# A change to a kernel

A Trainium2 kernel in raw Bass. Each change is traced through the code before it is run; then its result is given, and at the end why.

## The inputs

From the reference program:

~~~python
kernel_name = 'mk_recurrent_d2_jaxref_r8_5f2796'
~~~

The reference program's inputs, by name, type and shape:

~~~text
L0_attn_x: float32 [8, 512, 128]
L0_attn_down_w: float32 [128, 64]
L0_attn_down_b: float32 [64]
L0_attn_up_w: float32 [64, 128]
L0_attn_up_b: float32 [128]
L0_attn_norm1_w: float32 [64]
L0_attn_norm2_w: float32 [128]
L0_attn_qkv1_w: float32 [32, 96]
L0_attn_qkv1_b: float32 [96]
L0_attn_proj1_w: float32 [32, 32]
L0_attn_proj1_b: float32 [32]
L0_attn_rpb1: float32 [19, 8]
L0_attn_qkv2_w: float32 [32, 96]
L0_attn_qkv2_b: float32 [96]
L0_attn_proj2_w: float32 [32, 32]
L0_attn_proj2_b: float32 [32]
L0_attn_rpb2: float32 [39, 8]
L0_attn_ffn_w1: float32 [128, 256]
L0_attn_ffn_b1: float32 [256]
L0_attn_ffn_w2: float32 [256, 128]
L0_attn_ffn_b2: float32 [128]
L0_ffn_gate_w: float32 [8, 128]
L0_ffn_gate_b: float32 [8]
L0_ffn_w1: float32 [8, 256, 128]
L0_ffn_b1: float32 [8, 256]
L0_ffn_w3: float32 [8, 256, 128]
L0_ffn_b3: float32 [8, 256]
L0_ffn_w2: float32 [8, 128, 128]
L0_ffn_b2: float32 [8, 128]
L0_ffn_sw1: float32 [256, 128]
L0_ffn_sb1: float32 [256]
L0_ffn_sw3: float32 [256, 128]
L0_ffn_sb3: float32 [256]
L0_ffn_sw2: float32 [128, 128]
L0_ffn_sb2: float32 [128]
L1_attn_wq: float32 [128, 128]
L1_attn_wk: float32 [128, 128]
L1_attn_wv: float32 [128, 128]
L1_attn_wo: float32 [128, 128]
L1_attn_pope_bias: float32 [16, 8]
L1_ffn_ln_weight: float32 [128]
L1_ffn_router_w: float32 [128, 8]
L1_ffn_w1: float32 [8, 128, 352]
L1_ffn_w3: float32 [8, 128, 352]
L1_ffn_w2: float32 [8, 352, 128]
~~~

## The kernel

This version passes the check below. Parts that the changes do not touch are left out, as marked.

~~~python
from contextlib import ExitStack
import numpy as np
import concourse.bass as bass
from concourse import mybir
F32 = mybir.dt.float32
F32R = mybir.dt.float32r
I32 = mybir.dt.int32
ALU = mybir.AluOpType
ACT = mybir.ActivationFunctionType
AX = mybir.AxisListType
B, T, D = 8, 512, 128
NT = T // 128
TILES = B * NT
E = 8
WIN = (10, 20)
SHIFT = (5, 10)
NWIN = (13, 7)
GRP = (WIN[0] * NWIN[0], WIN[1] * NWIN[1])
PADT = 520
XIT_W = SHIFT[1] + 4 * GRP[1]
GROUPS = 3
QK_AT = {5: 0, 7: 1, 9: 2}
PIECES = {"mul0": [(0, 6), (6, 13)], "mul1": [(w, w + 1) for w in range(NWIN[1])]}
PIECE_AT = {"mul0": 17, "mul1": 17.5}
SPREAD = 0.3
LESS_AT, EXP_AT, SUM_AT, EVEN_AT, SPREAD_AT, OUT_AT = 11.5, 12, 13, 13.5, 14, 20
FRONT = 21
EARLY = 2
GD = 64 + E
CELL = WIN[1] ** 2
TURN0 = 3
S_AT = (0, NWIN[0] * WIN[0] ** 2)
S_W = S_AT[1] + NWIN[1] * WIN[1] ** 2
BLK = 512
NBLK = (2 * B * T + E * (BLK - 1)) // BLK
SLOTS = NBLK * BLK
PASSES = B + NBLK
WB_W = 4 * 128 + 4 + 128
LIMIT, ALPHA = 7.0, 1.702
H1, HD1 = 16, 8
FF = 352
FCH = [(0, 128), (128, 128), (256, 96)]
NCH = len(FCH)
PARTS = NBLK * NCH
V_W = H1 * (HD1 + 1) + 32 - (HD1 + 1)
SROWS = 48
MROW = 62
UNITS = 2 * B
STEPS = 32
TAIL_AT = {0: 0, 1: 1, 2: 2, 4: 3, 5: 4, 6: 5, 7: 6, 8: 7}
ROUTE_PARTS = 7
LEAD = 20
STEP1 = 6
ROUTE_AT = 7 * STEP1 + 8
SEND_AT = ROUTE_AT + ROUTE_PARTS + 1
BLOCKS_AT = SEND_AT + 72
MOVED = {'POOL': {('window', 11): 0.1, 'send': -5.1, ('tail', 2): 1.0, ('qk', 6): -0.6, 'sub1': -1, ('qk', 5): -1, 'split': 3.5, 'mul0': 0.3, ('qk', 2): 1.3, ('less', 0): 1.1, 'mul1': -1.1, ('tail', 3): 0.1, ('even', 0): -0.9, ('less', 1): -1.3}, 'DVE': {('less', 0): 0.9, ('even', 0): 0.6, ('even', 1): 0.3, ('tail', 1): 0.7, 'yev': 1.4, ('window', 14): -1.5, ('qk', 9): 1.5, ('window', 18): 0.1, ('qk', 6): 0.4, ('window', 11): 1.0, ('qk', 8): 0.1, ('qk', 7): 0.3, ('window', 20): -0.6, 'clip': 0.1, 'act': 0.4, ('window', 13): 0.6, ('window', 10): -0.5, ('window', 7): -0.4, 'mul0': 1.5, ('qk', 0): 1.5, ('qk', 2): -0.3, ('less', 1): -1}, 'PE': {'down_e': 1.7, ('tail', 6): -1, ('window', 10): 1.5, ('tail', 7): -0.8, ('window', 8): 0.8, 'sorted': -3.0, ('tail', 1): -0.6, ('tail', 0): -0.7, ('tail', 4): 0.5, ('pair', 1): 1, ('window', 4): -0.4, ('window', 3): -0.1, ('window', 6): 0.1}, 'ACT': {('tail', 6): -1, ('tail', 2): 0.3, ('window', 3): 0.8, 'split': -2.3, 'sorted': -2.6, ('window', 12): 0.4, 'silu': 1, ('gate', 0): -0.4, ('tail', 5): -0.5, ('tail', 0): -0.6, ('tail', 4): -0.3}, 'plan': {'period': 9, 'step': 3, 'start': 1}, 'SP': {('window', 14): 2.1, ('pair', 0): 2.2, 'yev': 5.5, 'split': 5.4}}
def plan0(engine):
    out = []
    for s in range(B + 4):
        for what, b in (("stats", s), ("norm", s - 1), ("down", s - 2), ("raw", s - 3), ("squares", s - 3), ("xi", s - 4)):
            if 0 <= b < B:
                out.append((what, b))
    out.append(("ready",))
    period, step, start = (MOVED["plan"][w] for w in ("period", "step", "start"))
    moved, timed = MOVED.get(engine, {}), []
    def put(at, *items):
        for item in items:
            kind = item[0::2] if item[0] in ("window", "qk", "tail", "pair", "gate", "less", "even") else item[0]
            timed.append((at + moved.get(kind, 0), item))
    for b in range(B):
        for n in range(FRONT):
            put(period * b + n, ("window", b, n))
            if n in QK_AT:
                put(period * b + n, ("qk", b, QK_AT[n]))
        for n, k in TAIL_AT.items():
            put(period * b + FRONT + n, ("tail", b, k))
        put(period * b + 9, ("split", b))
        for r in (1, 0):
            put(period * b + LESS_AT, ("less", b, r))
            put(period * b + EVEN_AT, ("even", b, r))
        for what, at in PIECE_AT.items():
            for n in range(len(PIECES[what])):
                put(period * b + at + SPREAD * n, (what, b, n))
    for n in range(ROUTE_PARTS):
        put(n, ("route", n))
    for g in range(TILES):
        put(ROUTE_PARTS + 1 + g // 2, ("send", g))
    put(ROUTE_PARTS + 20, ("trig",))
    for k in range(PASSES):
        at = start + step * k
        if k >= B:
            put(at - 1, ("sorted", k))
# ... lines 94 to 98 left out
    return out + [item for _, item in sorted(timed, key=lambda t: t[0])]
MOVED1 = {'DVE': {'norm_first': -1.8, 'hilo': 2.2, 'mix1': 1.1, 'sum_first': -3.1, 'mix_first': -3.0, 'stats_first': -2.5, 'mag_first': -1, 'hilo_first': -0.9, 'mag': 0.2, 'sum': 3, 'logitsev': 1.5, 'minus': 0.7, 'mix': -1.5, 'mix1_first': -5, 'max_first': -3.5, 'norm': -0.7}, 'POOL': {'stats_first': -0.5, 'mag': 1.3, 'hilo_first': -0.6, 'hilo': -0.4, 'get1': -0.9, 'send_first': 1, 'get_first': -2.9, 'send': -1.4, 'get': 0.1}, 'ACT': {'qkev_first': 0.7, 'sum1': 2.0, 'sum_first': -2.2, 'ln': 0.5, 'vev_first': 0.9, 'ln_first': -1.5, 'exp_first': 0.4, 'sum': 1.5, 'oe': 0.1, 'sum1_first': 2, 'route': 0.1}, 'PE': {'qk_first': 0.6, 'max_first': -0.4, 'norm': -1.9, 'turn': 0.1, 'logits_first': 0.1, 'route': 1, 'v_first': 0.3, 'qk': 0.6}, 'SP': {'mix1_first': 2.3, 'minus_first': 4.5, 'stack_first': -1.5, 'mix1': 2.6, 'minus': 3.4, 'stack': -1}}
def plan1(engine):
    count = LEAD + 16 * UNITS + 20
    slots = [[] for _ in range(count)]
    def put(slot, *items):
        slots[slot] += items
    def embed(at, b):
        for n, par in enumerate((2, 3, 0, 1)):
            put(at + n, ("qk", b, par), ("qkev", b, par))
        for n, which in enumerate((1, 0)):
            put(at + 4 + n, ("exp", b, which))
            put(at + 6 + n, ("ln", b, which))
        put(at + 8, ("mag", b))
        put(at + 10, ("hilo", b))
    for b in range(1, B):
        at = 1 if b == 1 else STEP1 * b - 1
# ... lines 116 to 147 left out
        at = max(BLOCKS_AT + 1 + 8 * b, LEAD + 32 * b + 41)
# ... lines 149 to 170 left out
def blocks_plan():
# ... lines 172 to 189 left out
    return out
def turns0(plan):
    uses = []
    for what, *a in plan:
        if what == "norm":
            uses.append(("xnt", a[0]))
        elif (what, *a) == ("route", 4):
            uses.append(("prefix",))
        elif what == "sorted":
            uses.append(("xs", a[0]))
        elif what == "tail" and a[1] not in (2, 3):
            uses.append((("proj", "up", None, None, "h", "ffn1a", "ffn1b", "ffn2")[a[1]], a[0]))
    return {use: n for n, use in enumerate(uses)}
def turns1(plan):
    uses = []
    for what, *a in plan:
        if what == "norm":
            uses.append(("xnt", a[0]))
        elif (what, *a) == ("route", 4):
            uses.append(("prefix",))
        elif what == "out":
            uses.append(("ott", a[0]))
        elif what in ("logits", "qk", "v", "turn", "oq", "wo", "xs") and (what, a[0]) != ("qk", 0):
            uses.append((what, *a))
    return {use: n for n, use in enumerate(uses)}
SIGNALS = {
# ... lines 216 to 221 left out
    "GpSimd":
        "prod rstd xi rstd0 x1_b split_lo pstep wsub weven wpv0 wpv1 rstd1 emb_k emb_q lo init_p",
    "VectorE":
        "init_v stats xn xi_raw prod_v wsub_v weven_v wpv0_v wpv1_v S_sb wmax0 wmax1 wsum wout0 wout1 "
        "lsub hot eb pos gw gused lused gg lc a yev x1 h0 s_done gsum x0 step "
        "stats1 xn1 h lsub1 hot1 eb1 pos1 gw1 emb_q0 hi lo0 mx m2 fused ot gsum1 out",
    "the last reader of a shared bank":
        "aux_free one_free",
    "DMA":
        "x_in0 x_in1 x_in2 x_in3 w_a w_b w_c zero0 zero1 sent wb0 wb1 wb2 wb3 xs0 xs1 sto0 sto1 yg0 yg1 "
        "wide0 wide1 staged split_out sent1 wh0 wh1 wd0 wd1 xs1_0 xs1_1 sto1_0 sto1_1 ygf "
        "stk0 stk1 stk2 mst0 mst1 mst2 ones stored",
}
def build(nc, A):
    ctx = ExitStack()
    with ctx:
        sem = {n: ctx.enter_context(nc.semaphore(n)) for n in " ".join(SIGNALS.values()).split()}
        def sb(name, shape, dt=F32, where=ctx):
            return where.enter_context(nc.sbuf_tensor(name, shape, dt))
        XS0D = nc.dram_tensor("XS0D", (SLOTS, D), F32, kind="Internal").ap()
        XS1D = nc.dram_tensor("XS1D", (SLOTS, D), F32, kind="Internal").ap()
        Y0D = nc.dram_tensor("Y0D", (SLOTS, D), F32, kind="Internal").ap()
        Y1D = nc.dram_tensor("Y1D", (SLOTS, D), F32, kind="Internal").ap()
        W1SD = nc.dram_tensor("W1SD", (E, 128, 4 * FF), F32, kind="Internal").ap()
        blocks = lambda d: d.rearrange("(j p t) d -> j p t d", p=128, t=NT)
        X = sb("X", [128, TILES, 128])
        XN = sb("XN", [128, TILES, 128])
        XNT = sb("XNT", [128, B, T])
        IDENT = sb("IDENT", [128, 128])
        ONES = sb("ONES", [128, 128])
        BELOW = sb("BELOW", [128, 128])
        COUNT = sb("COUNT", [128, E + NBLK])
        REV = sb("REV", [128, E])
        NHALF = sb("NHALF", [128, TILES])
        LNW = sb("LNW", [128, 1])
        ROUTW = sb("ROUTW", [128, E])
        WATT = sb("WATT", [128, 6, 128])
        TRIG = sb("TRIG", [128, 4, T])
        POPEB = sb("POPEB", [128, 2])
        PB = sb("PB", [128, 5, 2])
        STAT = sb("STAT", [128, 2, NT, 6])
        MV = sb("MV", [128, TILES, 2])
        VAR = sb("VAR", [128, TILES])
        SCALES = sb("SCALES", [128, 2, TILES])
        RAT = sb("RAT", [128, TILES])
        RS = sb("RS", [128, 4, TILES])
        CNT = sb("CNT", [128, 4, E])
        CMP = sb("CMP", [128, E, E])
        EBC = sb("EBC", [1, NBLK, E])
        EBS = sb("EBS", [1, NBLK])
        EB = [sb(f"EB{n}", [1, NBLK], I32) for n in range(2)]
        POS = [sb(f"POS{n}", [128, 2, TILES], I32) for n in range(2)]
        GW = [sb(f"GW{n}", [128, 2, TILES]) for n in range(2)]
        with ExitStack() as one:
            def sb0(name, shape, dt=F32):
                return sb(name, shape, dt, one)
            HEADSUM = sb0("HEADSUM", [128, 32])
            DOWN = sb0("DOWN", [128, GD])
            DOWNB = sb0("DOWNB", [128, GD])
            N1W = sb0("N1W", [64, 1])
            N2W = sb0("N2W", [128, 1])
            WQKV = sb0("WQKV", [64, 2, 96])
            QKVB = sb0("QKVB", [128, 2, 3])
            PROJ = sb0("PROJ", [128, 2, 4, 32])
            PROJB = sb0("PROJB", [64, 1])
            UPW = sb0("UPW", [65, 128])
            FB2 = sb0("FB2", [128, 128])
            SB2 = sb0("SB2", [128, 128])
            RPB = [sb0(f"RPB{r}", [128, 2 * WIN[r] - 1]) for r in range(2)]
            BIAS = [sb0(f"BIAS{r}", [128, WIN[r], WIN[r]]) for r in range(2)]
            LAST = [sb0(f"LAST{r}", [128, (4, 1)[r], WIN[r], WIN[r]]) for r in range(2)]
# ... lines 293 to 295 left out
            GATEB = sb0("GATEB", [128, E])
            WS0 = sb0("WS0", [128, WB_W])
            WB = sb0("WB", [128, 4, WB_W])
            B2 = sb0("B2", [128, 4, 128])
            ZERO = sb0("ZERO", [128, 512])
            XS = sb0("XS", [128, 2, NT, 128])
            XST = sb0("XST", [128, 2, T])
            AA = sb0("AA", [128, 2, T])
            H3 = sb0("H3", [128, 2, T])
            UL = sb0("UL", [128, 2, 2, T])
            YE = sb0("YE", [128, 2, NT, 128])
            XIR = sb0("XIR", [128, TILES, GD])
            SQ = sb0("SQ", [128, NT])
            SQX = sb0("SQX", [128, TILES])
            RSTD = sb0("RSTD", [128, 2, NT])
            RSTDX = sb0("RSTDX", [128, TILES])
            XIT = sb0("XIT", [64, XIT_W])
            QKV = [sb0(f"QKV{r}", [128, 3, 3, GRP[r]]) for r in range(2)]
            G = sb0("G", [128, 4, CELL])
            WD = sb0("WD", [128, 2, GROUPS, CELL])
            WM = sb0("WM", [128, 2, 40])
            WS = sb0("WS", [128, S_W])
            WO = [sb0(f"WO{r}", [128, GRP[r]]) for r in range(2)]
            PPT = sb0("PPT", [65, T])
            X1 = sb0("X1", [128, NT, 128])
            H = sb0("H", [128, NT, 128])
            HT = sb0("HT", [128, T])
            GL = sb0("GL", [128, 2, T])
            RT0 = sb0("RT0", [128, 10, TILES, E])
            STAGE = sb0("STAGE", [128, 2, FF])
            SPH = sb0("SPH", [128, 2, FF], F32R)
            SPL = sb0("SPL", [128, 2, FF], F32R)
        def sb1(name, shape, dt=F32, where=ctx):
            return sb(name, shape, dt, where)
        QS = sb1("QS", [128, 3, 4, T], F32R)
        KS = sb1("KS", [128, 3, 4, T], F32R)
        V = sb1("V", [128, 2, NT, V_W])
        MAG = sb1("MAG", [128, 4, T])
        EH = sb1("EH", [128, 4, T])
        P = sb1("P", [128, 2, 4, T])
        M2 = sb1("M2", [40, 2, T])
        MX = sb1("MX", [128, 2, NT, 8])
        OE = sb1("OE", [128, 2, T])
        OT = sb1("OT", [128, NT, 128])
        OTT = sb1("OTT", [128, T])
        DEN = sb1("DEN", [128, 2, 16])
# ... lines 342 to 345 left out
        with ExitStack() as early:
            YG = sb1("YG", [128, 2, 2, NT, 128], F32, early)
            X1N = sb1("X1N", [128, 2, NT, 128], F32, early)
            RT1 = sb1("RT1", [128, 10, TILES, E], F32, early)
        XRH = sb1("XRH", [128, 2, T], F32R)
        XRL = sb1("XRL", [128, 2, T], F32R)
        WH = sb1("WH", [128, 2, 4, FF], F32R)
        TH1 = sb1("TH1", [128, 2, T])
        SL = sb1("SL", [128, 2, T])
        YGF = A4[:, 0:2, :].rearrange("p k (t d) -> p k t d", t=NT)
        PS = ctx.enter_context(nc.psum_tensor("PS", [128, 8, 512], F32))
        first, second = plan0("PE"), plan1("PE")
        AUX, SHARED = turns0(first), turns1(second)
        begin = second.index(("h1", 0))
        end = second.index(("down", PARTS - 1))
        BEFORE = {w: sum(item[0] == w for item in second[:begin]) for w in ("max", "scores")}
        AFTER = {w: next(item for item in second[end:] if item[0] == w)[1:] for w in ("max", "scores")}
# ... lines 363 to 365 left out
        def bc(ap, shape, axis):
            return ap.unsqueeze(axis).to_broadcast(shape)
        def aux_filled(eng, *use):
            eng.wait_ge(sem["aux_full"], AUX[use] + 1)
            return PS[:, 7, :]
        def bank_filled(eng, *use):
            eng.wait_ge(sem["one_full"], SHARED[use] + 1)
            return PS[:, 7, :], sem["one_free"]
        def lo_done(eng, b):
            eng.wait_ge(*((sem["lo"], b) if b else (sem["lo0"], 1)))
        def made(eng, what, b, each, done=None):
            n = (b if b < EARLY else b - EARLY) * each + (each if done is None else done)
            eng.wait_ge(sem[what + ("_v" if b < EARLY else "")], n)
        def window_rows(r, b):
            return (WD[:, b % 2, 0:2] if r else WD[:, b % 2, 2:3]).rearrange("p c (n k) -> p (c n) k", k=WIN[r])
        def products(eng, go, b, c):
            base = GROUPS * b
            if c == 0:
                eng.wait_ge(sem["qkv_sb"], 2 * b + 2)
            if base + c:
                eng.wait_ge(sem["S"], base + c)
            r = int(c < 2)
            q, kk = (QKV[r][:, b % 3, j, :].rearrange("p (w q) -> p w q", q=WIN[r]) for j in range(2))
            flat = G[:].rearrange("p s a -> p (s a)")
            for lo, hi in [(0, 7), (7, 13)] if c == 2 else [(w, w + 1) for w in range(4 * c, 4 + 3 * c)]:
                full = [128, hi - lo, WIN[r], WIN[r]]
                at = WIN[r] ** 2 * (lo - 4 * (c == 1))
                dst = flat[:, at:at + (hi - lo) * WIN[r] ** 2].rearrange("p (w q k) -> p w q k", q=WIN[r], k=WIN[r])
                ins = eng.tensor_tensor(dst, bc(q[:, lo:hi], full, 3), bc(kk[:, lo:hi], full, 2), ALU.mult)
            go("prod" + ("_v" if b < EARLY else ""), ins)
        def less_max(eng, go, r, b):
            eng.wait_ge(sem[f"wmax{r}"], b + 1)
            t = window_rows(r, b)
            go("wsub" + ("_v" if b < EARLY else ""),
               eng.tensor_tensor(t, t, bc(WM[:, r], [128, 40, WIN[r]], 2), ALU.subtract))
        def even(eng, go, r, b):
            eng.wait_ge(sem["wsum"], b + 1)
            t = window_rows(r, b)
            go("weven" + ("_v" if b < EARLY else ""),
               eng.tensor_tensor(t, t, bc(WM[:, r], [128, 40, WIN[r]], 2), ALU.mult))
        def by_values(eng, go, r, b, piece):
            eng.wait_ge(sem[f"wide{r}"], 16 * (4, 7)[r] * (b + 1))
            k, (lo, hi) = WIN[r], piece
            t = WS[:, S_AT[r]:S_AT[r] + GRP[r] * k].rearrange("p (w q k) -> p w q k", w=NWIN[r], q=k)[:, lo:hi]
            v = QKV[r][:, b % 3, 2, :].rearrange("p (w k) -> p w k", k=k)[:, lo:hi]
            go(f"wpv{r}" + ("_v" if b < EARLY else ""),
               eng.tensor_tensor(t, t, bc(v, [128, hi - lo, k, k], 2), ALU.mult))
        def layer0_over(eng):
            eng.wait_ge(sem["s_done"], B)
            eng.wait_ge(sem["yev"], PASSES)
            for n in range(2):
                eng.wait_ge(sem[f"sto{n}"], 16 * len(range(n, NBLK, 2)))
            eng.wait_ge(sem["split_out"], 16 * 2 * E)
            eng.wait_ge(sem["zero1"], 16 * 3)
        block = ctx.enter_context(nc.Block())
        @block.sync
        def _(sp):
            x_t = A["x"].rearrange("(g p) d -> p g d", p=128)
            y_t = A["y"].rearrange("(b t p) d -> b p t d", b=B, t=NT)
            def load(dst, src, name):
                sp.dma_start(dst, src).then_inc(sem[name], 16)
            load(X[:, 0:8], x_t[:, 0:8], "x_in0")
            load(IDENT[:], A["ident"], "w_a")
# ... lines 429 to 447 left out
            load(POPEB[:], A["pope_bias"], "w_b")
            load(TRIG[:, 0:2, :], A["trig"], "w_b")
            load(LNW[:], A["ln_weight"], "w_b")
            load(ROUTW[:], A["router_w"], "w_b")
            sp.wait_ge(sem["init_p"], 1)
            for n, d in enumerate((XS0D, XS1D)):
                if n == 1:
                    load(PROJ[:], A["proj"], "w_c")
                    load(PROJB[:], A["projb"], "w_c")
                    load(UPW[:], A["up_w"], "w_c")
                    load(FW1[:], A["ffn_w1"], "w_c")
                    load(FB1[:], A["ffn_b1"], "w_c")
                    load(FW2[:], A["ffn_w2"].rearrange("(c p) d -> p c d", c=2), "w_c")
                    load(WATT[:], A["watt"], "w_c")
                    load(STAGE[:, 0], A["w1"][0], "staged")
                    load(STAGE[:, 1], A["w3"][0], "staged")
# ... lines 464 to 466 left out
            def passing(k):
                j = k - B + 2
                if 0 <= j < NBLK:
                    if j == 0:
                        sp.wait_ge(sem["eb"], 1)
                    if j >= 4:
                        sp.wait_ge(sem["yev"], B + j - 4 + 1)
                    e = sp.value_load(EB[0][0:1, j:j + 1], min_val=0, max_val=E - 1)
                    load(WB[:, j % 4], A["wb"][bass.ds(e, 1)].rearrange("o p f -> p (o f)"), f"wb{j % 4}")
                    load(B2[:, j % 4], A["b2"][bass.ds(e, 1)].partition_broadcast(128), f"wb{j % 4}")
                    if j == 0:
                        sp.wait_ge(sem["sent"], 16 * 2 * TILES)
                    if j >= 2:
                        sp.wait_ge(sem["aux_full"], AUX["xs", B + j - 2] + 1)
                    load(XS[:, j % 2], blocks(XS0D)[j], f"xs{j % 2}")
            def split(e):
                sp.wait_ge(sem["split_lo"], e + 1)
                load(W1SD[e, :, 0:2 * FF], SPH[:].rearrange("p s f -> p (s f)").bitcast(F32), "split_out")
                load(W1SD[e, :, 2 * FF:4 * FF], SPL[:].rearrange("p s f -> p (s f)").bitcast(F32), "split_out")
                if e + 1 < E:
                    load(STAGE[:, 0], A["w1"][e + 1], "staged")
                    load(STAGE[:, 1], A["w3"][e + 1], "staged")
            def spread(b):
                made(sp, "weven", b, 2)
                for r in (1, 0):
                    if b:
                        sp.wait_ge(sem[f"wout{r}"], b)
                    wide = WS[:, S_AT[r]:S_AT[r] + GRP[r] * WIN[r]].rearrange("p (w a) -> p w a", a=WIN[r] ** 2)
                    for s in range(4):
# ... lines 496 to 504 left out
            for what, *a in plan0("SP"):
# ... lines 506 to 509 left out
                elif what == "yev" and a[0] >= B:
                    j = a[0] - B
                    sp.wait_ge(sem["yev"], B + j + 1)
                    load(blocks(Y0D)[j], YE[:, j % 2], f"sto{j % 2}")
                elif what == "split":
                    split(*a)
            layer0_over(sp)
            def stack(u):
                b, half = divmod(u, 2)
                if u >= 3:
                    sp.wait_ge(sem["pv"], 8 * (u - 2))
                for part, src in (("hi", EH), ("lo", MAG)):
                    lo_done(sp, b) if part == "lo" else sp.wait_ge(sem["hi"], b + 1)
                    for dst, at, low in ((QS, 0, (0, 0, 1)), (KS, 2, (0, 1, 0))):
                        if u == 0 and dst is KS:
# ... lines 525 to 531 left out
            def turn(u):
                for part in range(2):
                    sp.wait_ge(sem["m2"], 2 * u + part + 1)
                    for par in range(2):
                        row = 64 * par + MROW + part
                        at = 32 * (u % 2) + 4 * par
                        load(QS[row:row + 1, u % 3].bitcast(F32), M2[at:at + 4, part, :], f"mst{u % 3}")
            def up_weights(j):
                if j == 0:
                    sp.wait_ge(sem["gw1"], 2)
                e = sp.value_load(EB[1][0:1, j:j + 1], min_val=0, max_val=E - 1)
                if j >= 2:
                    sp.wait_ge(sem["hid3"], NCH * (j - 1))
                load(WH[:, j % 2].rearrange("p s f -> p (s f)").bitcast(F32),
                     W1SD[bass.ds(e, 1)].rearrange("o p f -> p (o f)"), f"wh{j % 2}")
            def down_weights(j):
                e = sp.value_load(EB[1][0:1, j:j + 1], min_val=0, max_val=E - 1)
                if j >= 2:
                    sp.wait_ge(sem["y1"], NCH * (j - 1))
                load(W2[:, j % 2].rearrange("p c d -> p (c d)"),
                     A["w2"][bass.ds(e, 1)].rearrange("o p f -> p (o f)"), f"wd{j % 2}")
            def block_rows(j):
                if j == 0:
                    sp.wait_ge(sem["sent1"], 16 * 2 * TILES)
                if j >= 2:
                    sp.wait_ge(sem["one_full"], SHARED["xs", j - 2] + 1)
                load(XS1[:, j % 2], blocks(XS1D)[j], f"xs1_{j % 2}")
            for n in range(2):
# ... lines 560 to 565 left out
            for what, *a in plan1("SP"):
# ... lines 567 to 576 left out
                elif what == "yev":
                    j = a[0]
                    sp.wait_ge(sem["y1ev"], j + 1)
                    load(blocks(Y1D)[j], YE1[:, j % 2], f"sto1_{j % 2}")
                elif what == "mix1":
                    sp.wait_ge(sem["out"], a[0] + 1)
                    load(y_t[a[0]], tiles(X, a[0]), "stored")
            sp.wait_ge(sem["stored"], 16 * B)
        @block.tensor
        def _(pe):
            def signal(ins, name):
                ins.then_inc(sem[name], 1)
            def aux(*use):
                if AUX[use]:
                    pe.wait_ge(sem["aux_free"], AUX[use])
                return PS[:, 7, :]
            def tok_matmul(out, lhs, rhs):
                for t in range(NT):
                    ins = pe.matmul(out[:, t], lhs[:, 128 * t:128 * t + 128], rhs, start=True, stop=True)
                return ins
            def turned(out, src):
                for t in range(NT):
                    ins = pe.transpose(out[:, 128 * t:128 * t + 128], src[:, t, :], IDENT[:])
                return ins
            def prefix(out, hot):
                flat = hot.rearrange("p t e -> p (t e)")
                pe.matmul(out[:, 0:TILES * E], BELOW[:], flat, start=True, stop=True)
                return pe.matmul(out[:, TILES * E:2 * TILES * E], ONES[:], flat, start=True, stop=True)
            def norm(b):
                out = aux("xnt", b)
                pe.wait_ge(sem["xn"], b + 1)
                signal(turned(out, tiles(XN, b)), "aux_full")
            def down(b):
                pe.wait_ge(sem["aux_free"], AUX["xnt", b] + 1)
                if b >= 2:
                    pe.wait_ge(sem["xi_raw"], b - 1)
                signal(tok_matmul(ntok(PS[:, 4 + b % 2, 0:NT * GD]), XNT[:, b], DOWN[:]), "down")
            def window(b, n):
                if n == 3:
                    pe.wait_ge(sem["xi"], b + 1)
# ... lines 617 to 629 left out
                if n - 1 in QK_AT:
# ... lines 631 to 641 left out
                    signal(ins, "S")
            def tail(b, k):
                if k == 0:
                    bank = aux("proj", b)
# ... lines 646 to 676 left out
            def pair_up(k, pair):
                w, x = (WS0, XNT[:, k]) if k < B else (WB[:, (k - B) % 4], XST[:, k % 2])
                if k >= B and pair == 0:
                    j = k - B
                    pe.wait_ge(sem[f"wb{j % 4}"], 32 * (j // 4 + 1))
                    pe.wait_ge(sem["aux_free"], AUX["xs", k] + 1)
                if k:
                    pe.wait_ge(sem[("gused", "lused")[pair]], k)
                for m in range(2):
                    at = 128 * (2 * pair + m)
                    ins = pe.matmul(PS[:, 2 * pair + m, :], w[:, at:at + 128], x, start=True, stop=True)
                signal(ins, ("gpair", "lpair")[pair])
            def sorted_rows(k):
                j = k - B
                out = aux("xs", k)
                pe.wait_ge(sem[f"xs{j % 2}"], 16 * (j // 2 + 1))
                signal(turned(out, XS[:, j % 2]), "aux_full")
            def expert_down(p):
                pe.wait_ge(sem["a"], p + 1)
                if p:
                    pe.wait_ge(sem["yev"], p)
                else:
                    pe.wait_ge(sem["lsub"], 1)
                w = WS0 if p < B else WB[:, (p - B) % 4]
                for t in range(NT):
                    out = PS[:, 6, 128 * t:128 * t + 128]
                    ins = pe.matmul(out, AA[:, p % 2, 128 * t:128 * t + 128], w[:, 516:644], start=True, stop=True)
                signal(ins, "y")
            pe.wait_ge(sem["w_a"], 16 * 3)
            pe.wait_ge(sem["init_v"], 1)
            for what, *a in plan0("PE"):
# ... lines 708 to 711 left out
                elif what == "ready":
                    pe.wait_ge(sem["w_b"], 16 * 20)
                    pe.wait_ge(sem["w_c"], 16 * 7)
                    pe.wait_ge(sem["init_p"], 5)
                elif (what, *a) == ("route", 4):
# ... lines 717 to 730 left out
            def bank(*use):
                n = SHARED[use]
                if n:
                    pe.wait_ge(sem["one_free"], n)
                return PS[:, 7, :], "one_full"
            def norm1(b):
                out, full = bank("xnt", b)
                pe.wait_ge(sem["xn1"], b + 1)
                signal(turned(out, X1N[:, b % 2]), full)
            def logits1(b):
                out, full = bank("logits", b)
                signal(tok_matmul(out[:, 0:NT * E].rearrange("p (t e) -> p t e", e=E), XNT[:, b], ROUTW[:]), full)
            def qk(b, n):
                out, full = bank("qk", b, n) if b else (PS[:, n, :], "qk_first")
                if b == 0:
                    pe.wait_ge(sem["one_free"], SHARED["xnt", 0] + 1)
                signal(pe.matmul(out, WATT[:, n, :], XNT[:, b], start=True, stop=True), full)
            def values(b):
                out, full = bank("v", b)
                signal(tok_matmul(ntok(out), XNT[:, b], WATT[:, 4, :]), full)
            def row_max(u, i):
                s = STEPS * u + i
                hp, t, par = i // 8, i // 2 % 4, i % 2
                if i == 0:
                    pe.wait_ge(sem[f"stk{u % 3}"], 16 * 12 * (u // 3 + 1))
                    if u == 0:
                        pe.wait_ge(sem["ones"], 64)
                if s >= 4 and par == 0:
                    pe.wait_ge(sem["mx"], s // 2 - 1)
                rows = slice(64 * par, 64 * par + MROW)
                signal(pe.matmul(PS[:, s % 4, :], QS[rows, u % 3, hp, 128 * t:128 * t + 128], KS[rows, u % 3, hp, :],
                                 start=True, stop=True), "ms")
            def turn(u):
                out, full = bank("turn", u)
                pe.wait_ge(sem["mx"], STEPS // 2 * (u + 1))
                for t in range(NT):
                    ins = pe.transpose(out[0:8, 128 * t:128 * t + 128], MX[:, u % 2, t, :], IDENT[:])
                signal(ins, full)
# ... lines 769 to 797 left out
            def oq(grp):
                out, full = bank("oq", grp)
                pe.wait_ge(sem["oe"], grp + 1)
                for t in range(NT):
                    ins = pe.transpose(out[:, 128 * t:128 * t + 128], OE[:, grp % 2, 128 * t:128 * t + 128], IDENT[:])
                signal(ins, full)
# ... lines 804 to 818 left out
            def sorted_rows(j):
                out, full = bank("xs", j)
                pe.wait_ge(sem[f"xs1_{j % 2}"], 16 * (j // 2 + 1))
                signal(turned(out, XS1[:, j % 2]), full)
# ... lines 823 to 877 left out
        def _(act):
            def go(name, *a, **k):
                act.activation(*a, **k).then_inc(sem[name], 1)
            def norm(b):
                go("aux_free", XNT[:, b], aux_filled(act, "xnt", b), ACT.Copy)
            def window(b, n):
                if n == 3:
                    act.wait_ge(sem["xit_tp"], b + 1)
# ... lines 886 to 897 left out
                if n == EXP_AT:
                    made(act, "wsub", b, 2)
                    go("wexp", WD[:, b % 2], WD[:, b % 2], ACT.Exp)
            def tail(b, k):
                if k == 0:
                    go("aux_free", PPT[0:64], aux_filled(act, "proj", b)[0:64], ACT.Identity, bias=PROJB[:, 0:1])
# ... lines 904 to 914 left out
            def gate(k, s):
                bias = WS0[:, 512:516] if k < B else WB[:, (k - B) % 4, 512:516]
                act.wait_ge(sem[("gpair", "lpair")[s]], k + 1)
                if k:
                    act.wait_ge(sem[("gused", "lused")[s]], k)
                go(("h3g", "h3l")[s], H3[:, s, :], PS[:, 2 * s + 1, :], ACT.Identity, bias=bias[:, 2 * s + 1:2 * s + 2])
            def silu(k):
                act.wait_ge(sem["gg"], k + 1)
                if k >= 2:
                    act.wait_ge(sem["a"], k - 1)
                go("th", UL[:, k % 2, 0, :], UL[:, k % 2, 0, :], ACT.Silu, scale=ALPHA)
            def split(e):
                act.wait_ge(sem["staged"], 32 * (e + 1))
                if e:
                    act.wait_ge(sem["split_out"], 32 * e)
                go("split_hi", SPH[:], STAGE[:], ACT.Copy)
            for what, *a in plan0("ACT"):
                if what == "norm":
                    norm(*a)
                elif what == "ready":
                    act.wait_ge(sem["w_b"], 16 * 20)
                    act.wait_ge(sem["w_c"], 16 * 7)
                    act.wait_ge(sem["init_v"], 3)
                elif what == "squares":
# ... lines 939 to 966 left out
            def relu_abs(b, n):
                if n == 2 and b:
                    for u in (2 * b - 2, 2 * b - 1):
                        act.wait_ge(sem[f"stk{u % 3}"], 16 * 12 * (u // 3 + 1))
                if b:
                    src, free = bank_filled(act, "qk", b, n)
                else:
                    act.wait_ge(sem["qk_first"], (n + 2) % 4 + 1)
                    src, free = PS[:, n, :], sem["qk_free"]
                act.activation(EH[:, n, :], src, ACT.Relu)
                act.activation(MAG[:, n, :], src, ACT.Abs).then_inc(free, 1)
            def softplus(b, which, step):
                at = slice(2 * which, 2 * which + 2)
                if step == "exp":
                    for n in (2 * which, 2 * which + 1):
                        if b:
                            act.wait_ge(sem["one_free"], SHARED["qk", b, n] + 1)
                        else:
                            act.wait_ge(sem["qk_free"], (n + 2) % 4 + 1)
# ... lines 986 to 991 left out
            def values(b):
                src, free = bank_filled(act, "v", b)
                if b == 0:
                    act.wait_ge(sem["init_p"], 6)
                if b >= 2:
                    act.wait_ge(sem["pv"], 16 * (b - 1))
                heads = V[:, b % 2, :, 0:H1 * (HD1 + 1)].rearrange("p t (h d) -> p t h d", h=H1)
                act.activation(heads[:, :, :, 0:HD1], src.rearrange("p (t h d) -> p t h d", t=NT, h=H1),
                               ACT.Copy).then_inc(free, 1)
            def scores(u, i):
                n, half = divmod(i, 2)
                m = 8 * u + n
                act.wait_ge(sem["st"], 4 * m + 2 * half + 2)
                if m >= 2:
                    act.wait_ge(sem["pv"], m - 1)
                go("ex", P[:, m % 2, 2 * half:2 * half + 2, :], PS[:, 4:6, :], ACT.Exp, scale=HD1 ** -0.5)
            def gate(q):
                m = FCH[q % NCH][1]
                act.wait_ge(sem["hid1"], q + 1)
                if q >= 2:
                    act.wait_ge(sem["fused"], q - 1)
                go("th1", TH1[0:m, q % 2, :], PS[0:m, 2 * (q % 2), :], ACT.Tanh, scale=0.5)
            def sorted_rows(j):
                src, _ = bank_filled(act, "xs", j)
                if j >= 2:
                    act.wait_ge(sem["hid3"], NCH * (j - 1))
                go("xrh", XRH[:, j % 2, :], src, ACT.Copy, scale=LNW[:, 0:1])
            def block_out(j):
                act.wait_ge(sem["y1"], NCH * (j + 1))
                if j >= 2:
                    act.wait_ge(sem[f"sto1_{j % 2}"], 16 * (j // 2))
                go("y1ev", YE1[:, j % 2].rearrange("p t d -> p (t d)"), PS[:, 4 + j % 2, :], ACT.Copy, scale=0.5)
            def first_keys():
                for part, src in (("hi", EH), ("lo", MAG)):
                    act.wait_ge(sem["lo0" if part == "lo" else "hi"], 1)
                    for r in range(3):
                        if (r == 1) == (part == "lo"):
                            for par in range(2):
                                row = 64 * par + 16 * r
                                act.dma_start(KS[row:row + 16, 0].bitcast(F32),
                                              src[0:64, 2 + par, :]).then_inc(sem["stk0"], 16)
# ... lines 1033 to 1080 left out
        def _(pool):
            done = {}
            def go(name, ins):
                done[name] = done.get(name, 0) + 1
                ins.then_inc(sem[name], 1)
                pool.wait_ge(sem[name], done[name])
            def rsqrt(dst, src, scale, eps, name):
                n = src.shape[1]
                go("pstep", pool.tensor_scalar(VAR[:, 0:n], src, scale, eps, ALU.mult, ALU.add))
                go(name, pool.tensor_tensor(dst, VAR[:, 0:n], NHALF[:, 0:n], ALU.pow))
# ... lines 1091 to 1095 left out
            for what, *a in plan0("POOL"):
# ... lines 1097 to 1106 left out
                elif what == "ready":
                    pool.wait_ge(sem["w_b"], 16 * 20)
                    for r in range(2):
                        w = WIN[r]
# ... lines 1111 to 1113 left out
                        last = LAST[r][:].rearrange("p w q k -> p w (q k)")
                        go("init_p", pool.tensor_tensor(last, last, bc(BIAS[r][:].rearrange("p q k -> p (q k)"),
                                                                       [128, (4, 1)[r], w * w], 1), ALU.add))
                elif what == "send":
                    g = a[0]
                    if g == 0:
                        pool.wait_ge(sem["pos"], 2)
                        pool.wait_ge(sem["zero0"], 16 * 3)
                    for k in range(2):
                        pool.indirect_dma_start(XS0D, bass.IndirectOffsetOnAxis(POS[0][:, k, g:g + 1], 0), XN[:, g, :],
                                                None).then_inc(sem["sent"], 16)
                elif what == "less" and a[0] >= EARLY:
                    less_max(pool, go, a[1], a[0])
                elif what == "even" and a[0] >= EARLY:
                    even(pool, go, a[1], a[0])
                elif what in ("mul0", "mul1") and a[0] >= EARLY:
                    by_values(pool, go, int(what == "mul1"), a[0], PIECES[what][a[1]])
                elif what == "qk" and a[0] >= EARLY:
                    products(pool, go, *a)
                elif what == "tail" and a[1] == 2:
                    pool.wait_ge(sem["sqs0"], a[0] + 1)
                    rsqrt(SCALES[:, 0, 0:NT], SQ[:], 1.0 / 128, 1e-6, "rstd0")
                elif what == "tail" and a[1] == 3:
                    pool.wait_ge(sem["h0"], a[0] + 1)
                    go("x1_b", pool.tensor_tensor(X1[:], X1[:], bc(FB2[:], [128, NT, 128], 1), ALU.add))
                elif what == "split":
                    pool.wait_ge(sem["split_hi"], a[0] + 1)
                    go("split_lo", pool.tensor_tensor(SPL[:], STAGE[:], SPH[:].bitcast(F32), ALU.subtract))
            layer0_over(pool)
            def scales(b):
                pool.wait_ge(sem["stats1"], b + 1)
                eps = 1e-5
                var = tiles(MV, b)[:, :, 1]
                for n, (k, c) in enumerate(((1.0, eps), (1.0 + eps, eps * eps))):
                    go("pstep", pool.tensor_scalar(VAR[:, 0:NT], var, k, c, ALU.mult, ALU.add))
                    go("rstd1", pool.tensor_tensor(SCALES[:, n, NT * b:NT * b + NT], VAR[:, 0:NT], NHALF[:, 0:NT], ALU.pow))
            def gather(b, src, pos, dst, name):
                for k in range(2):
                    for t in range(NT):
                        g = NT * b + t
                        pool.indirect_dma_start(dst[:, k, t, :], None, src,
                                                bass.IndirectOffsetOnAxis(pos[:, k, g:g + 1], 0)).then_inc(sem[name], 16)
            for what, *a in plan1("POOL"):
# ... lines 1157 to 1165 left out
                elif what == "send":
# ... lines 1167 to 1171 left out
                    pool.indirect_dma_start(XS1D, bass.IndirectOffsetOnAxis(POS[1][:, k, g:g + 1], 0), XN[:, g, :],
                                            None).then_inc(sem["sent1"], 16)
                elif what == "mag":
                    b = a[0]
# ... lines 1176 to 1197 left out
        def _(dve):
            count = [0]
            def go(name, ins):
                ins.then_inc(sem[name], 1)
            def step(ins):
                count[0] += 1
                ins.then_inc(sem["step"], 1)
                dve.wait_ge(sem["step"], count[0])
            n_init = [0]
            def init(ins):
                n_init[0] += 1
                ins.then_inc(sem["init_v"], 1)
                dve.wait_ge(sem["init_v"], n_init[0])
            def statistics(b, name):
                for t in range(NT):
                    ins = dve.bn_stats(STAT[:, b % 2, t, :], X[:, NT * b + t, :])
                step(ins)
                for t in range(NT):
                    ins = dve.bn_aggr(MV[:, NT * b + t, :], STAT[:, b % 2, t, :])
                go(name, ins)
                dve.wait_ge(sem[name], b + 1)
            def normalise(b, dst, scale, name):
                for t in range(NT):
                    ins = dve.tensor_scalar(dst[:, t, :], X[:, NT * b + t, :], MV[:, NT * b + t, 0:1], scale[:, t:t + 1],
                                            ALU.subtract, ALU.mult)
                go(name, ins)
# ... lines 1224 to 1310 left out
            def window_max(b, r):
                dve.wait_ge(sem["S_sb"], GROUPS * b + (3, 2)[r])
                if b:
                    made(dve, "weven", b - 1, 2)
                go(f"wmax{r}", dve.tensor_reduce(WM[:, r], window_rows(r, b), AX.X, ALU.max))
            def window_sum(b):
                dve.wait_ge(sem["wexp"], b + 1)
                for r in range(2):
                    ins = dve.tensor_reduce(WM[:, r], window_rows(r, b), AX.X, ALU.add)
                step(ins)
                go("wsum", dve.reciprocal(WM[:], WM[:]))
            def window_out(b, r):
                made(dve, f"wpv{r}", b, len(PIECES[f"mul{r}"]))
                if b and r == 0:
                    dve.wait_ge(sem["aux_full"], AUX["proj", b - 1] + 1)
                wide = WS[:, S_AT[r]:S_AT[r] + GRP[r] * WIN[r]].rearrange("p (n k) -> p n k", k=WIN[r])
                go(f"wout{r}", dve.tensor_reduce(WO[r][:], wide, AX.X, ALU.add))
            def window(b, n):
                if n - 2 in QK_AT:
                    c = QK_AT[n - 2]
# ... lines 1331 to 1350 left out
            def tail(b, k):
                if k == 1:
                    ps = aux_filled(dve, "up", b)
                    dve.tensor_tensor(X1[:], ntok(ps), tiles(XN, b), ALU.add).then_inc(sem["aux_free"], 1)
                    dve.wait_ge(sem["aux_free"], AUX["up", b] + 1)
                    dve.sem_inc(sem["x1"], 1)
                if k == 3:
                    dve.wait_ge(sem["rstd0"], b + 1)
                    go("h0", dve.tensor_tensor(H[:], X1[:], bc(SCALES[:, 0, 0:NT], [128, NT, 128], 2), ALU.mult))
                if k == 7:
                    ps = aux_filled(dve, "ffn2", b)
                    if b == 0:
                        dve.wait_ge(sem["sent"], 16 * 2 * TILES)
                    dve.wait_ge(sem["x1_b"], b + 1)
                    dve.tensor_tensor(tiles(XN, b), ntok(ps), X1[:], ALU.add).then_inc(sem["aux_free"], 1)
                    dve.wait_ge(sem["aux_free"], AUX["ffn2", b] + 1)
                    dve.sem_inc(sem["s_done"], 1)
            def gate(k, s):
                bias = WS0[:, 512:516] if k < B else WB[:, (k - B) % 4, 512:516]
                dve.wait_ge(sem[("gpair", "lpair")[s]], k + 1)
                dve.wait_ge(sem[("h3g", "h3l")[s]], k + 1)
                if k >= 2:
                    dve.wait_ge(sem["a"], k - 1)
                go(("gused", "lused")[s], dve.scalar_tensor_tensor(UL[:, k % 2, s, :], PS[:, 2 * s, :],
                                                                   bias[:, 2 * s:2 * s + 1], H3[:, s, :],
                                                                   ALU.add, ALU.mult))
            def clip(k):
                dve.wait_ge(sem["gused"], k + 1)
                u = UL[:, k % 2, 0, :]
                go("gg", dve.tensor_scalar(u, u, LIMIT, None, ALU.min))
                dve.wait_ge(sem["lused"], k + 1)
                v = UL[:, k % 2, 1, :]
                go("lc", dve.tensor_scalar(v, v, LIMIT, -LIMIT, ALU.min, ALU.max))
            def act_product(e):
                dve.wait_ge(sem["th"], e + 1)
                dve.wait_ge(sem["lc"], e + 1)
                if e >= 2:
                    dve.wait_ge(sem["y"], e - 1)
                go("a", dve.scalar_tensor_tensor(AA[:, e % 2, :], UL[:, e % 2, 1, :], 1.0, UL[:, e % 2, 0, :],
                                                 ALU.add, ALU.mult))
            def expert_out(p):
                dve.wait_ge(sem["y"], p + 1)
                y = ntok(PS[:, 6, :])
                if p < B:
                    go("yev", dve.scalar_tensor_tensor(shared(p), y, 1.0 / ALPHA, bc(SB2[:], [128, NT, 128], 1),
                                                       ALU.mult, ALU.add))
                else:
                    j = p - B
                    if j >= 2:
                        dve.wait_ge(sem[f"sto{j % 2}"], 16 * (j // 2))
                    go("yev", dve.scalar_tensor_tensor(YE[:, j % 2], bc(B2[:, j % 4], [128, NT, 128], 1), ALPHA, y,
                                                       ALU.mult, ALU.add))
# ... lines 1403 to 1418 left out
            for what, *a in plan0("DVE"):
# ... lines 1420 to 1426 left out
                elif what == "raw":
                    b = a[0]
                    if b == 0:
                        dve.wait_ge(sem["w_a"], 16 * 3)
                    dve.wait_ge(sem["down"], b + 1)
                    go("xi_raw", dve.tensor_tensor(tiles(XIR, b), ntok(PS[:, 4 + b % 2, 0:NT * GD]),
                                                   bc(DOWNB[:], [128, NT, GD], 1), ALU.add))
                elif what == "ready":
                    dve.wait_ge(sem["w_b"], 16 * 20)
                    init(dve.tensor_scalar(QKVB[:, :, 0:1], QKVB[:, :, 0:1], 0.5, None, ALU.mult))
                    init(dve.tensor_scalar(ROUTW[:], ROUTW[:], LNW[:, 0:1], None, ALU.mult))
# ... lines 1438 to 1463 left out
            def embed():
                dve.wait_ge(sem["soft"], 1)
                step(dve.tensor_tensor(MAG[:, 2:4], MAG[:, 2:4], EH[:, 2:4], ALU.add))
                step(dve.tensor_tensor(MAG[:, 2:4], MAG[:, 2:4], TRIG[:, 2:4], ALU.mult))
                dve.wait_ge(sem["soft"], 2)
                mag, rel = MAG[:, 0:2], EH[:, 0:2]
                step(dve.tensor_tensor(mag, mag, rel, ALU.add))
                go("emb_q0", dve.tensor_tensor(mag, mag, bc(TRIG[:, 0], [128, 2, T], 1), ALU.mult))
            def prod(q):
                m = FCH[q % NCH][1]
                dve.wait_ge(sem["th1"], q + 1)
                u = SL[0:m, q % 2, :]
                step(dve.scalar_tensor_tensor(u, TH1[0:m, q % 2, :], 1.0, PS[0:m, 2 * (q % 2), :], ALU.add, ALU.mult))
                dve.wait_ge(sem["hid3"], q + 1)
                if q >= 3:
                    dve.wait_ge(sem["y1"], q - 2)
                go("fused", dve.tensor_tensor(A4[0:m, q % 3, :], u, PS[0:m, 2 * (q % 2) + 1, :], ALU.mult))
            def sorted_rest(j):
                src, free = bank_filled(dve, "xs", j)
                dve.wait_ge(sem["xrh"], j + 1)
                dve.scalar_tensor_tensor(XRL[:, j % 2, :], src, LNW[:, 0:1], XRH[:, j % 2, :].bitcast(F32),
                                         ALU.mult, ALU.subtract).then_inc(free, 1)
            def mix(b, g, th, s, done):
                dve.wait_ge(sem[done], b + 1)
                step(dve.scalar_tensor_tensor(g, ntok(th), 1.0, g, ALU.add, ALU.mult))
                step(dve.scalar_tensor_tensor(g, g, 0.5, s, ALU.mult, ALU.mult))
                go("x0" if done == "gth" else "out", dve.tensor_tensor(tiles(X, b), tiles(X, b), g, ALU.add))
# ... lines 1491 to 1580 left out
def kernel(**inputs):
# ... lines 1582 to 1585 left out
    def expert(w1, w3, b1, b3, w2):
        w = np.stack([w1[::2], w3[::2], w1[1::2], w3[1::2]]).transpose(2, 0, 1).reshape(128, 512)
        b = np.stack([b1[::2], b3[::2], b1[1::2], b3[1::2]], 1)
        return np.concatenate([w, b, w2.T], 1)
# ... lines 1590 to 1609 left out
    qkvb = np.tile(np.stack([g[f"L0_attn_qkv{r + 1}_b"].reshape(3, 32).T for r in range(2)], 1), (4, 1, 1))
    mask = [np.zeros((128, n), np.float32) for n in (4 * WIN[0] ** 2, CELL)]
    for r, (row, at) in enumerate(((120, 3 * WIN[0] ** 2), (24, 0))):
# ... lines 1613 to 1617 left out
    arrays = {
# ... lines 1619 to 1621 left out
        "count": np.tile(count, (128, 1)),
        "headsum": np.kron(np.eye(32, dtype=np.float32), np.ones((4, 1), np.float32)),
        "rev": np.tile(np.arange(E, 0, -1, dtype=np.float32), (128, 1)),
# ... lines 1625 to 1627 left out
        "rpb1": np.tile(g["L0_attn_rpb1"][::-1].T, (16, 1)), "mask1": mask[0],
        "rpb2": np.tile(g["L0_attn_rpb2"][::-1].T, (16, 1)), "mask2": mask[1],
# ... lines 1630 to 1644 left out
    for n, a in arrays.items():
        ins[f"in_{n}"] = dense(a)
        aps[n] = nc.dram_tensor(f"in_{n}", a.shape, mybir.dt.from_np(a.dtype), kind="ExternalInput").ap()
    aps["y"] = nc.dram_tensor("out_y", (B * T, D), F32, kind="ExternalOutput").ap()
# ... lines 1649 to 1652 left out
~~~

## The check

Each version is built for the chip and then run in the instruction-level simulator with its race detector on. The run must end, and the outputs must be finite and agree with the reference within bounds. A version can fail by a data race, a semaphore race, a deadlock, NaN or inf, wrong values, a read of memory that it has not written, or a refusal by the build. The simulator fills memory that was never written with NaN and refuses most reads of bytes that still belong to an earlier tile.

## Change 1, to the kernel above

~~~diff
--- before.py
+++ after.py
@@ -26,6 +26,7 @@
 LESS_AT, EXP_AT, SUM_AT, EVEN_AT, SPREAD_AT, OUT_AT = 11.5, 12, 13, 13.5, 14, 20
 FRONT = 21
 EARLY = 2
+BATCH_AT = (0, 9, 18, 27, 36, 45, 54, 63)
 GD = 64 + E
 CELL = WIN[1] ** 2
 TURN0 = 3
@@ -62,7 +63,7 @@
             if 0 <= b < B:
                 out.append((what, b))
     out.append(("ready",))
-    period, step, start = (MOVED["plan"][w] for w in ("period", "step", "start"))
+    step, start = (MOVED["plan"][w] for w in ("step", "start"))
     moved, timed = MOVED.get(engine, {}), []
     def put(at, *items):
         for item in items:
@@ -70,18 +71,18 @@
             timed.append((at + moved.get(kind, 0), item))
     for b in range(B):
         for n in range(FRONT):
-            put(period * b + n, ("window", b, n))
+            put(BATCH_AT[b] + n, ("window", b, n))
             if n in QK_AT:
-                put(period * b + n, ("qk", b, QK_AT[n]))
+                put(BATCH_AT[b] + n, ("qk", b, QK_AT[n]))
         for n, k in TAIL_AT.items():
-            put(period * b + FRONT + n, ("tail", b, k))
-        put(period * b + 9, ("split", b))
+            put(BATCH_AT[b] + FRONT + n, ("tail", b, k))
+        put(BATCH_AT[b] + 9, ("split", b))
         for r in (1, 0):
-            put(period * b + LESS_AT, ("less", b, r))
-            put(period * b + EVEN_AT, ("even", b, r))
+            put(BATCH_AT[b] + LESS_AT, ("less", b, r))
+            put(BATCH_AT[b] + EVEN_AT, ("even", b, r))
         for what, at in PIECE_AT.items():
             for n in range(len(PIECES[what])):
-                put(period * b + at + SPREAD * n, (what, b, n))
+                put(BATCH_AT[b] + at + SPREAD * n, (what, b, n))
     for n in range(ROUTE_PARTS):
         put(n, ("route", n))
     for g in range(TILES):
@@ -1120,6 +1121,8 @@
                         pool.wait_ge(sem["pos"], 2)
                         pool.wait_ge(sem["zero0"], 16 * 3)
                     for k in range(2):
+                        if 2 * g + k >= 2:
+                            pool.wait_ge(sem["sent"], 16 * (2 * g + k - 1))
                         pool.indirect_dma_start(XS0D, bass.IndirectOffsetOnAxis(POS[0][:, k, g:g + 1], 0), XN[:, g, :],
                                                 None).then_inc(sem["sent"], 16)
                 elif what == "less" and a[0] >= EARLY:
~~~

### Trace

1. The diff, hunk by hunk.
   - Hunk 1 adds the module constant `BATCH_AT`, eight integers. It touches no buffer.
   - Hunk 2 removes `period` from the tuple unpacked in `plan0`. `MOVED["plan"]` itself is unchanged.
   - Hunk 3 replaces `period * b` with `BATCH_AT[b]` in the `window`, `qk`, `tail`, `split`, `less`, `even` and `mul` placements.
   - Hunk 4 adds, in the Pool `send` branch of layer 0, a wait on `sent` ahead of each indirect DMA whose number 2g+k is at least 2. It touches semaphore `sent`, and the DMAs around it touch XS0D, XN and POS[0].

2. Do hunks 1 to 3 change any plan? `MOVED['plan']` has 'period': 9, so `period * b` gave 0, 9, 18, 27, 36, 45, 54, 63 for b = 0..7. `BATCH_AT` lists exactly these. The first trip, `("window", 0, 0)`, is at 0 both ways. The middle trip `("tail", 4, 7)` is at 36 + 21 + 8 = 65 both ways. The last, `("tail", 7, 7)`, is at 63 + 29 = 92 both ways. Sort keys and insertion order are equal, so every engine's list, `turns0` and all `AUX` numbers stay as they were.

3. Are the names sound after the edit? The generator now yields two values for `step, start`, and the unpack has two targets. `BATCH_AT` has B = 8 entries and b runs 0..7. The visible use `at = start + step * k` still has both names. Lines 94 to 98 are left out; whether they name `period` cannot be read, and nothing printed suggests it.

4. The `send` branch. Per g = 0..31 the Pool issues two DMAs, numbered n = 2g + k, each with `.then_inc(sem["sent"], 16)`, 64 in all. The new line is `pool.wait_ge(sem["sent"], 16 * (2 * g + k - 1))` for n >= 2.
   - n = 0 and n = 1: no new wait; two DMAs are in flight and the final value is 32.
   - n = 2 (g=1, k=0): wait for 16, with DMAs 0 and 1 issued.
   - n = 3 (g=1, k=1): wait for 32, with DMAs 0, 1 and 2 issued.
   - n = 32 (g=16, k=0): wait for 496, with DMAs 0..31 issued and at most 512 reachable.
   - n = 63 (g=31, k=1): wait for 992, with DMAs 0..62 issued and at most 1008 reachable.

5. Can the new wait block for ever? Each threshold 16(n-1) is below 16n, what the already issued DMAs supply. Those DMAs need nothing later from Pool: their indices were waited for by `pool.wait_ge(sem["pos"], 2)` and the zeroing by `zero0` at 48. The plan puts g in order, from slot `ROUTE_PARTS + 1 + g // 2`, with the same 'send' shift of -5.1 for all. A stable sort keeps g ascending, so the formula matches the issue count. No hang arises here.

6. Which increments can meet the wait? At n = 2 the threshold is 16 and both DMA 0 and DMA 1 are outstanding. Nothing on Pool waited for either one alone. Eight from each can arrive while DMA 0 is still moving data. Is there an ordering that makes DMA 0 finish first? Both go out on the Pool queue, but the Trainium skill's DMA page says two DMAs on the same queue are not ordered in completion. It also warns that where two DMAs in flight share one semaphore, a wait for a count below the full total can pass before the earlier one has landed. So value 16 does not identify DMA 0.

7. Does a later trip repair this? At n = 3 the threshold is 32 with three DMAs issued: any two of 0, 1 and 2 can meet it. At n = 32 the threshold 496 is 31 completions out of 32 issued. Each wait admits one missing DMA, and the missing one is not determined. The condition holds at every one of the 62 waits, since issued total minus threshold is always 16.

8. Do other waits in the printed code have this form? It is worth testing as a contrast.
   - `sp.wait_ge(sem["sent"], 16 * 2 * TILES)` asks for 1024, the whole total of 64 DMAs.
   - `wb{j % 4}` asks for 32 * (j // 4 + 1), with two loads per block in each slot; a next load into that slot waits for `yev` of the block four before, so the threshold is the complete count then issued.
   - `xs{j % 2}` asks for 16 * (j // 2 + 1). The reload waits for `AUX["xs", B + j - 2] + 1`, which follows the PE's read after its own wait on that semaphore, so again no excess is in flight.
   - `staged` asks for 32 * (e + 1), and the next pair is issued only after `split_lo` reaches e + 1; `split_out` asks for 32 * e with just 2e stores issued.
   - Each of these takes the full issued count. The new wait is of a different kind: a partial count with two transfers outstanding.

9. Does any data depend on the ambiguous wait? The scatter writes XS0D rows at the positions in POS[0] and reads XN tiles. DVE's `tail` k == 7 overwrites XN only after `dve.wait_ge(sem["sent"], 16 * 2 * TILES)` at b == 0, and SP reads XS0D after the same 1024. Those remain full totals, so the bytes are still right and no data race is added. The new wait is a throttle only; it creates no protection that a reader uses.

10. Neighbours on Pool. Around the new waits stand `less_max`, `even`, `products`, `rsqrt` and the `split_lo` work, in the same program order as before. Their semaphores gain no new incrementer. A delayed Pool only postpones them, and the DMAs it waits for run on the DMA engines without them. The waits take no space and have no operand, so build limits are not involved.

11. Weighing. The plan edit is inert. The throttle neither deadlocks nor alters values, since the consumers keep full-count waits. What remains is a wait on `sent` that different increments can satisfy, first at g = 1, k = 0 with threshold 16 against DMAs 0 and 1. That is a property of the program and not of one schedule, and the race detector examines semaphores. The residual doubt is whether the detector treats transfers of one Pool queue as finishing in order; the skill gives no such order. The forecast is a semaphore race at the first throttled send.

Verdict before the run: it fails with a semaphore race (chance of passing: 14 in 100).

### Result

The version failed with a semaphore race.

~~~text
SemaphoreRace: Pool (I-9473) waits for semaphore $214 sent >= 16, which can be met by Pool (I-9467) (incremented it to 16) and also by Pool (I-9470) (incremented it to 32): on hardware the wait may pass after either.
~~~

## Trying a fix

Step 6 found it: I-9473 is the send at g = 1, k = 0, and its `sent` >= 16 can be met by I-9467 or I-9470, sends 0 and 1. A repair needs full counts: one wait per pair, 32 * g, keeps two in flight.

~~~diff
--- before.py
+++ after.py
@@ -1121,7 +1121,7 @@
                         pool.wait_ge(sem["pos"], 2)
                         pool.wait_ge(sem["zero0"], 16 * 3)
+                    if g:
+                        pool.wait_ge(sem["sent"], 16 * 2 * g)
                     for k in range(2):
-                        if 2 * g + k >= 2:
-                            pool.wait_ge(sem["sent"], 16 * (2 * g + k - 1))
                         pool.indirect_dma_start(XS0D, bass.IndirectOffsetOnAxis(POS[0][:, k, g:g + 1], 0), XN[:, g, :],
                                                 None).then_inc(sem["sent"], 16)
~~~

Before pair g exactly 2g sends are issued, so 32g needs them all, and the pair's own increments are ordered after the wait: g = 1 asks 32, g = 31 asks 992. At most two sends stay in flight. The counted sends need nothing later from Pool, so no deadlock follows. The consumers' total of 1024 is unchanged. A left-out reader of `period` is the small remaining doubt. Chance of passing: 94 in 100.

The patched version passed the check.

The run confirms that each pair's full-count wait removes the race and that the build and values hold; the patched version was not run on a chip. It cures the ambiguity but adds more order than a limit of two needs: send k = 0 of pair g also waits for send k = 1 of pair g - 1, so the overlap between pairs is given up. The plan edit stays; no run tested it alone.

## Why change 1 failed

The message gives the rule: a wait is refused when an increment that it does not count can help to meet it, and that increment is ordered neither after the wait nor after the increments that it counts. The Trainium skill's DMA page gives the ground, that transfers in flight on one semaphore make a partial count ambiguous.

By the code only the checker objects as far as the data goes. Before the change Pool had no throttle, and the two other printed waits on `sent`, in SP before it reads XS0D and in DVE before it overwrites XN, asked for all 64 scatters, as they still do. The limit of two is not assured on a chip: at threshold 16 eight increments may have come from each of sends 0 and 1, and the third send then starts with both unfinished. The failing version on a chip: not run.

The trace in hindsight. The forecast before the first run was right. Step 6 decided it and holds, as does the difference of 16 in step 7. The sentence in step 7 that each wait admits one missing DMA is false: the 16 missing increments can be spread over several DMAs, as step 6 had seen with eight from each. Step 3 rested on left-out lines for whether `period` is used there; the patched version passed with the plan edit in place, so no missing name stops it. The first result also settles the doubt of step 11 for this wait: the detector does not take the increments of the two scatters on the one Pool queue as landing in order. That the bytes stay right in the failing version, step 9, follows from the full-count waits and is not run.

To carry over. When a throttle is added to DMAs that share a semaphore, compare each threshold with the total issued on it at that point. If it is lower, and an increment beyond it is ordered neither after the wait nor after the increments that the wait counts, wait for the full count before each group, or, to keep a sliding overlap, give each in-flight slot its own semaphore and wait for its full count.
